# A change to a kernel

A Trainium2 kernel in raw Bass for eight cores. Each change is traced through the code before it is run; then its result is given, and at the end why.

## The inputs

The reference program's inputs, by name, type and shape, before any split over the cores:

~~~text
L0_attn_u: float32 [8, 512, 128]
L0_attn_W_in: float32 [772, 128]
L0_attn_conv_w: float32 [512, 1, 4]
L0_attn_conv_b: float32 [512]
L0_attn_W_rxbc: float32 [512, 256]
L0_attn_W_rdt: float32 [4, 256]
L0_attn_dt_bias: float32 [4]
L0_attn_A_log: float32 [4]
L0_attn_D_param: float32 [4]
L0_attn_norm_w: float32 [256]
L0_attn_W_out: float32 [128, 256]
L0_ffn_centroids: float32 [8, 128]
L0_ffn_ln_g: float32 [8, 128]
L0_ffn_ln_b: float32 [8, 128]
L0_ffn_w1: float32 [8, 512, 128]
L0_ffn_b1: float32 [8, 512]
L0_ffn_w2: float32 [8, 128, 512]
L0_ffn_b2: float32 [8, 128]
L1_attn_Wq: float32 [128, 128]
L1_attn_Wk: float32 [128, 128]
L1_attn_Wv: float32 [128, 128]
L1_ffn_cn_w1: float32 [128, 128]
L1_ffn_cn_b1: float32 [128]
L1_ffn_cn_w2: float32 [128, 64]
L1_ffn_cn_b2: float32 [64]
L1_ffn_cn_w3: float32 [64, 32]
L1_ffn_cn_b3: float32 [32]
L1_ffn_cn_w4: float32 [32, 1]
L1_ffn_cn_b4: float32 [1]
L1_ffn_gc_w1: float32 [128, 64]
L1_ffn_gc_b1: float32 [64]
L1_ffn_gc_w2: float32 [64, 32]
L1_ffn_gc_b2: float32 [32]
L1_ffn_gc_w3: float32 [32, 1]
L1_ffn_gc_b3: float32 [1]
L1_ffn_adaptive_range: float32 [1]
L2_attn_W_kqv: float32 [384, 128]
L2_ffn_gate_w: float32 [16, 128]
L2_ffn_w_gate: float32 [16, 128, 64]
L2_ffn_w_up: float32 [16, 128, 64]
L2_ffn_w_down: float32 [16, 64, 128]
L2_ffn_sw_gate: float32 [128, 64]
L2_ffn_sw_up: float32 [128, 64]
L2_ffn_sw_down: float32 [64, 128]
L3_attn_q_w: float32 [128, 128]
L3_attn_q_b: float32 [128]
L3_attn_k_w: float32 [128, 128]
L3_attn_k_b: float32 [128]
L3_attn_v_w: float32 [128, 128]
L3_attn_v_b: float32 [128]
L3_attn_out_w: float32 [128, 128]
L3_attn_out_b: float32 [128]
L3_attn_rel_embed: float32 [40, 16]
L3_attn_gru_const: float32 [1, 16, 1, 1]
L3_attn_gru_w: float32 [8, 8]
L3_attn_gru_b: float32 [8]
L3_ffn_W_exp: float32 [128, 512]
L3_ffn_b_exp: float32 [512]
L3_ffn_up_weights: float32 [9, 256, 2, 2]
L3_ffn_up_bias: float32 [512]
L3_ffn_down_weights: float32 [9, 256, 2, 2]
L3_ffn_W_con: float32 [512, 128]
L3_ffn_b_con: float32 [128]
L3_ffn_down_bias: float32 [128]
~~~

## The kernel

This version passes the check below. Parts that the changes do not touch are left out, as marked.

~~~python
from contextlib import ExitStack, contextmanager
import numpy as np
import concourse.bass as bass
from concourse import mybir
F32 = mybir.dt.float32
ACT = mybir.ActivationFunctionType
ALU = mybir.AluOpType
AX = mybir.AxisListType
P = 128
CORES = 8
NT = 512
TOK = NT
CK = TOK // P
# ... lines 14 to 23 left out
def signals(nc, *names):
    with ExitStack() as ctx:
        own = {n: ctx.enter_context(nc.semaphore(n)) for n in names}
# ... lines 27 to 34 left out
HALVES = [slice(h * TOK // 2, (h + 1) * TOK // 2) for h in range(2)]
HALF = TOK // 2
NORM = ("x_out", "n_centred", "n_squared", "n_var", "n_ln", "n_rstd", "n_out")
def norm_on_tensor(pe, s, mem, x, banks, outs_per_half):
    ps = mem["ps"]
    for h, cols in enumerate(HALVES):
# ... lines 41 to 43 left out
    for h, cols in enumerate(HALVES):
        pe.wait_ge(s["n_squared"], h + 1)
        pe.matmul(ps[banks[2 + h]][:, 0:HALF], mem["ones_mean"][:, :], mem["n_sq"][:, cols], start=True, stop=True).then_inc(s["n_var"], 1)
def norm_on_scalar(act, s, mem, banks):
    ps, sq, rs = mem["ps"], mem["n_sq"], mem["n_rs"]
    for h, cols in enumerate(HALVES):
        act.wait_ge(s["n_centred"], h + 1)
        act.activation(sq[:, cols], ps[banks[h]][:, 0:HALF], ACT.Square).then_inc(s["n_squared"], 1)
    for h, cols in enumerate(HALVES):
        act.wait_ge(s["n_var"], h + 1)
        act.activation(rs[:, cols], ps[banks[2 + h]][:, 0:HALF], ACT.Ln, bias=mem["eps"][:, 0:1]).then_inc(s["n_ln"], 1)
        act.wait_ge(s["n_ln"], h + 1)
        act.activation(rs[:, cols], rs[:, cols], ACT.Exp, scale=-0.5).then_inc(s["n_rstd"], 1)
def norm_on_vector(dve, s, mem, dst, banks):
    for h, cols in enumerate(HALVES):
        dve.wait_ge(s["n_rstd"], h + 1)
        dve.tensor_tensor(dst[:, cols], mem["ps"][banks[h]][:, 0:HALF], mem["n_rs"][:, cols], ALU.mult).then_inc(s["n_out"], 1)
NE = 8
FT = 4
NHM = 4
HF = 64
DI = NHM * HF
C_T, B_T, X_T = 0, 1, (2, 3)
PRE = (B_T, C_T, X_T[0], X_T[1])
HN = CK * NHM
BT_COLS = (CK - 1) * P
START_SWEEPS = 2
# ... lines 71 to 78 stand in the diff
        def sb(name, shape, dt=F32):
            return ctx.enter_context(nc.sbuf_tensor("l0_" + name, shape, dt))
        x0 = sb("x0", [P, TOK])
        gff = sb("gff", [P, TOK])
# ... lines 83 to 94 stand in the diff
        mix = mixture_memory(sb, pb[:, :, :].rearrange("p h c -> p (h c)"), mem, A, xn, gff)
        mix["coef_dram"] = nc.dram_tensor("moe_coef", (NE, TOK), F32, kind="Internal").ap()
        routed = prepared
        if True:
            with ExitStack() as setup:
                def own_sb(name, shape, dt=F32):
                    return setup.enter_context(nc.sbuf_tensor("l0_" + name, shape, dt))
                w_in = m["dtx"][:, :, :].rearrange("p a b -> p (a b)")[:, 0:6 * P].rearrange("p (k e) -> p k e", k=6)
                w_dt = own_sb("w_dt", [P, NHM])
                raw = [m[n][:, :, :, :].rearrange("p c h t -> p (c h t)")[:, k * (3 + TOK):(k + 1) * (3 + TOK)] for n, k in
                       (("decay", 0), ("decay", 1), ("decay", 2), ("lda_upto", 0))]
                conv_w, conv_b, vec = own_sb("conv_w", [P, 4, 4]), own_sb("conv_b", [P, 4]), own_sb("vec", [P, 4])
# ... lines 107 to 122 left out
def halved(t):
    dims = [f"d{n}" for n in range(len(t.shape) - 1)]
    flat = t[tuple(slice(None) for _ in t.shape)].rearrange(f"p {' '.join(dims)} -> p ({' '.join(dims)})")
    half = flat[:, 0:int(np.prod(t.shape[1:])) // 2].bitcast(mybir.dt.bfloat16)
# ... lines 127 to 133 left out
OWN, FROM, INTO = 0, 1, 2
UP, DOWN = 0, 1
# ... lines 136 to 146 left out
def setup_stage(nc, mem, A, x0, m, start, w, f, memory, bias_dram, signal, w_in, w_dt, raw, conv_w, conv_b, vec, w_out, w_raw, wdt_raw):
    ps = mem["ps"]
    pin, zs, xn = m["pin"], m["zs"], w["xn"]
# ... lines 150 to 153 left out
    IN_BANK = (0, 1, 2, 0, 1, 2)
    MEAN_BANK, SMALL_BANK, ROW_BANK = 4, 3, 0
    def width(side):
# ... lines 157 to 163 stand in the diff
            for n, k, side, b, st in butterfly_blocks(g):
                if k >= 2:
                    engine.wait_ge(s["mixed"], block_of(k - 2, side, b) + 1)
                scale = coef[:, side, INTO if side == UP else FROM, st, b:b + 1]
                dst = mats[:, 2 * (k % 2) + side, b, :]
                if side == UP:
                    engine.activation(dst, swap[:, st, :], ACT.Copy, scale=scale).then_inc(s["crossed_up"], 1)
                else:
                    engine.tensor_tensor(dst, swap[:, st, :], scale.to_broadcast([P, P]), ALU.mult).then_inc(s["crossed_down"], 1)
# ... lines 173 to 222 left out
        def _(pool):
            pool.memset(mem["ones_mean"][:, :], 1.0 / P).then_inc(s["set"], 1)
            pool.memset(mem["eps"][:, :], LN_EPS).then_inc(s["set"], 1)
            pool.memset(mem["ones"][:, :], 1.0).then_inc(s["set"], 1)
            pool.memset(mem["zeros"][:, :], 0.0)
            for r in raw:
                pool.memset(r[:, 0:3], 0.0).then_inc(s["raw_zero"], 1)
# ... lines 230 to 235 left out
            pool.tensor_tensor(wdt_raw[:, :, :], wdt_raw[:, :, :], vec[:, 2:4][:, :, None].to_broadcast([P, 2, NHM]), ALU.mult).then_inc(s["wdt"], 1)
            for part in range(W_PARTS):
                pool.wait_ge(s["wdt"], 2 * part + 1)
                pool.tensor_copy(m["w_rdt"][:, :, part, :], wdt_raw[:, :, :]).then_inc(s["wdt"], 1)
                if part < W_PARTS - 1:
                    pool.wait_ge(s["wdt"], 2 * part + 2)
                    pool.tensor_tensor(wdt_raw[:, :, :], wdt_raw[:, :, :], m["w_rdt"][:, :, part, :], ALU.subtract).then_inc(s["wdt"], 1)
# ... lines 243 to 254 stand in the diff
                if k >= 3:
                    pe.wait_ge(s["newest"], k - 2)
                pe.matmul(ps[IN_BANK[k]][:, :], w_in[:, k, :], xn[:, :], start=True, stop=True).then_inc(s["projected"], 1)
            def bias_row(c):
                if c == 0:
                    pe.wait_ge(s["rows_loaded"], 32)
                    pe.wait_ge(s["newest"], 4)
                else:
                    pe.wait_ge(s["row_done"], c)
                pe.matmul(ps[ROW_BANK][0:NH, :], rel_embed[:, :], onehot[:, c * 512:(c + 1) * 512], start=True, stop=True).then_inc(s["row_mm"], 1)
# ... lines 265 to 271 left out
            pe.matmul(ps[MEAN_BANK][:, :], mem["ones_mean"][:, :], xn[:, :], start=True, stop=True).then_inc(s["ln_mm"], 1)
# ... lines 273 to 312 left out
        def _(act):
            def projected(k):
# ... lines 315 to 365 left out
        def _(dve):
# ... lines 367 to 400 left out
            dve.tensor_tensor(key[:, :, :], key[:, :, :], affx[:, :, None].to_broadcast([P, CK, NE]), ALU.is_equal).then_inc(s["oh"], 1)
# ... lines 402 to 412 left out
            taps((0, 1), (1, 2))
            dve.wait_ge(s["ln_c"], 1)
            dve.wait_ge(s["ln_rs"], 1)
# ... lines 416 to 424 stand in the diff
            move(dve, 4)
            taps((2, 3), (1, 2))
            move(dve, 5)
            dve.wait_ge(s["expd"], 1)
            dve.tensor_scalar(m["a_neg"][:, :], m["a_neg"][:, :], -1.0, None, ALU.mult)
            move(dve, 6)
            dve.wait_ge(s["dt_mm"], 1)
            dve.tensor_copy(m["dt_raw"][:, :], ps[SMALL_BANK][:, 0:CK * NHM])
# ... lines 433 to 437 left out
def mixture_memory(sb, lent, mem, A, xn, gff):
    w = dict(xn=xn, gff=gff)
    at = 0
    for name, shape in (("w1", (NE, FT * P)), ("w2", (NE, FT, P)), ("cbc", (NE, TOK)), ("h", (FT, TOK))):
# ... lines 442 to 444 left out
        at += size
    w.update(
        xe=sb("xe", [P, NE, TOK]), xh=mem["ln_xc"][:, :, :].rearrange("p k t -> p (k t)"),
        sq=mem["ln_sq"][:, :, :].rearrange("p k t -> p (k t)"), rstd=mem["ln_rs"][:, :, :].rearrange("p k t -> p (k t)"),
        cent=sb("cent", [P, NE]), ln_g=sb("ln_g", [P, NE]), ln_b=sb("ln_b", [P, NE]), b1=sb("b1", [NE, FT * P]), b2=sb("b2", [P, NE]),
        rank=sb("rank", [P, CK, NE]), aff=sb("aff", [P, CK, NE]), affx=sb("affx", [P, CK]), ea=sb("ea", [P, CK, NE]), key=sb("key", [P, CK, NE]),
        coef=sb("coef", [P, CK, NE]), coefT=sb("coefT", [NE, TOK]), pickT=sb("pickT", [NE, TOK]))
    w["tmp"] = (w["sq"], w["rstd"])
    w["loads"] = [(w["cent"][:, :], A["cent"]), (w["rank"][:, :, :], A["rank"]), (w["ln_g"][:, :], A["ln_g"]), (w["ln_b"][:, :], A["ln_b"]),
                  (w["b1"][:, :], A["b1"]), (w["b2"][:, :], A["b2"]), (w["w1"][:, :, :], A["w1"]), (w["w2"][:, :, :, :], A["w2"])]
    return w
MIX_FIRST = 4
# ... lines 457 to 464 stand in the diff
    return range(first, first + FILL.get(k, {}).get(place, 0))
def finished(done):
    return [n for n in range(FT) if UPS * (n + 1) - 1 in done], [e for e in range(NE) if ALL_UPS + FT * (e + 1) - 1 in done]
def weighable(k):
    return range(max(0, units(k, "head").stop - ALL_UPS) // FT) if k in FILL else range(NE)
def newly_weighable(k):
# ... lines 471 to 478 stand in the diff
ENDING = ("diff", "worst_done", "worst_mm", "out_mm", "gated", "gate_done", "scaled", "flag_done", *NORM)
NORM_BANKS = (2, 3, 4, 5)
def recurrence(nc, mem, sweeps, out, w=None, loaded=None, routed=None, later=()):
    ps = mem["ps"]
    LAST = len(sweeps) - 1
    from_zero = w is not None
    def is_low(k):
        return "low" in sweeps[k]
    def count(name, k, i):
        if name in EXACT:
            return PER_SWEEP[name] * (sum(not is_low(q) for q in range(k)) + (1 if from_zero and name == "y_kept" else 0)) + i
        return PER_SWEEP[name] * (k - (1 if from_zero and name in FED_BACK else 0)) + i
    def chunk(c):
# ... lines 492 to 497 stand in the diff
        return a[:, c * NHM:(c + 1) * NHM][:, :, None].to_broadcast([P, NHM, HF])
    D_BANK = (0, 1, 0, 1)
    dt_bank = ps[4][:, BT_COLS:BT_COLS + W_PARTS * HN].rearrange("p (c k h) -> p c k h", c=CK, k=W_PARTS)
    small_bank = ps[4][:, BT_COLS + W_PARTS * HN:BT_COLS + (W_PARTS + 2) * HN]
    UP_BANKS = (6, 7)
    with stage(nc, *PER_SWEEP, *(MIXED if w else ()), *(ENDING if out else ())) as (block, s):
        def need(engine, name, k, i):
            engine.wait_ge(s[name], count(name, k, i))
# ... lines 506 to 514 left out
        def _(pe):
# ... lines 516 to 534 left out
            def fill(k, place):
                if w is not None:
                    for n in units(k, place):
                        unit(n)
            def sweep(k, m):
                w_r, w_rdt, Yb, av, lda, lda_upto, bT, dtx, dtxe, S, GM = (m[n] for n in (
                    "w_r", "w_rdt", "Yb", "act", "lda", "lda_upto", "bT", "dtx", "dtxe", "S", "GM"))
                fed = k or not from_zero
                parts = 1 if is_low(k) else W_PARTS if k < START_SWEEPS + 2 else W_PARTS - 1
                def turn(to, a):
# ... lines 545 to 558 stand in the diff
                    if k:
                        need(pe, "fed_back", k - 1, 2)
                    for c in range(CK):
                        for h in range(2):
                            last = pe.matmul(dt_bank[:, c, 0:parts, :], Yb[:, h, chunk(c)], w_rdt[:, h, 0:parts, :], start=(h == 0), stop=(h == 1))
                    last.then_inc(s["dt_mm"], 1)
                    feed_back(1)
                if w is not None and k == 0:
                    pe.wait_ge(loaded, 16 * (len(w["loads"]) - MIX_FIRST))
                fill(k, "head")
                need(pe, "lda_done", k, 1)
                pe.matmul(small_bank[:, 0:HN], m["after"][:, :], lda[:, :], start=True, stop=True)
                pe.matmul(small_bank[:, HN:2 * HN], m["ones"][:, :], lda[:, :], start=True, stop=True).then_inc(s["small_mm"], 1)
# ... lines 572 to 592 left out
                for j in range(2):
                    need(pe, "act_done", k, 3 + j)
                    for c in range(CK):
                        last = turn(xT_bank(c)[:, j * P:(j + 1) * P], av[:, X_T[j], chunk(c)])
# ... lines 597 to 599 left out
                fill(k, "cross")
                def chunk_state(c):
                    need(pe, "dtxe_done", k, c + 1)
                    pe.matmul(state_bank(c), bT[:, c, :], dtxe[:, c, :], start=True, stop=True).then_inc(s["st_mm"], 1)
                need(pe, "Gm_done", k, 1)
# ... lines 605 to 647 stand in the diff
                g = sweeps[LAST]["g"]
                need(pe, "y_done", LAST, 2)
                for h in range(2):
# ... lines 651 to 654 left out
                pe.transpose(ps[1][0:1, 0:P], out["worst"][:, :], mem["ident"][:, :]).then_inc(s["worst_mm"], 1)
        @block.gpsimd
        def _(pool):
            def picked_input(e):
                t = w["h"][:, e, :] if e < FT else w["tmp"][e % 2]
                pool.wait_ge(routed["t_ready"], e + 1)
                pool.tensor_tensor(w["xe"][:, e, :], w["xe"][:, e, :], t, ALU.mult).then_inc(s["xe_done"], 1)
# ... lines 662 to 668 stand in the diff
                    pool.wait_ge(s["summed"], e)
                pool.tensor_tensor(w["gff"][:, :], (w["gff"] if e else w["xn"])[:, :], w["tmp"][e % 2], ALU.add).then_inc(s["summed"], 1)
            w_raw, w_r = (w["cbc"][:, 0:2, :], sweeps[0]["w_r"]) if w is not None else (None, None)
            for k, m in enumerate(sweeps):
                need(pool, "lda_done", k, 1)
# ... lines 674 to 679 stand in the diff
                if w is not None and k == 0:
                    pool.wait_ge(routed["pick_spread"], 16)
                    for e in range(FT):
                        picked_input(e)
                    pool.tensor_tensor(w_raw, w_raw, w_r[:, 0, :, :], ALU.subtract).then_inc(s["rest"], 1)
# ... lines 685 to 688 left out
                    pool.tensor_tensor(w_r[:, 2, :, :], w_raw, w_r[:, 1, :, :], ALU.subtract).then_inc(s["rest"], 1)
# ... lines 690 to 697 left out
        def _(act):
# ... lines 699 to 701 left out
            def filled(k, place):
                if w is not None:
                    for f in finished(units(k, place))[0]:
                        hidden(f)
            def sweep(k, m):
                fed = k or not from_zero
                av, dt_w, dt_abs, small, E, t1, g, rs = (m[n] for n in ("act", "dt_w", "dt_abs", "small", "E", "t1", "g", "rs"))
                if fed:
                    need(act, "dt_pre", k, 1)
                act.activation(dt_abs[:, :], m["dtr" if fed and is_low(k) else "dt_raw"][:, :], ACT.Exp, scale=-1.0).then_inc(s["dtr_done"], 1)
                need(act, "dt_w_done", k, 4)
                act.activation(dt_abs[:, :], dt_w[:, :], ACT.Abs).then_inc(s["dt_abs_done"], 1)
                need(act, "dt_abs_done", k, 1)
                act.activation(dt_abs[:, :], dt_abs[:, :], ACT.Exp, scale=-1.0).then_inc(s["dt_exp"], 1)
                need(act, "dt_exp", k, 1)
                act.activation(dt_abs[:, :], dt_abs[:, :], ACT.Ln, bias=1.0).then_inc(s["dt_log"], 1)
                act.preload_act_table_set("silu_and_others")
                filled(k, "head")
                for n, p in enumerate(PRE):
                    if fed:
                        need(act, "pre_done", k, n + 1)
                    act.activation(av[:, p, :], (av if fed and is_low(k) else m["pin"])[:, p, :], ACT.Silu).then_inc(s["act_done"], 1)
                act.preload_act_table_set("natural_log_exp_and_others")
                need(act, "small_moved", k, 1)
                act.activation(small[:, :], small[:, :], ACT.Exp).then_inc(s["small_done"], 1)
                for c in range(CK):
                    if c == 2:
                        need(act, "bT_mm", k, 1)
                        act.activation(m["bT"][:, :, :].rearrange("p c n -> p (c n)"), ps[4][:, 0:BT_COLS], ACT.Copy).then_inc(s["bT_done"], 1)
# ... lines 731 to 739 stand in the diff
                    act.wait_ge(s["rest"], 1)
                    act.activation(sweeps[0]["w_r"][:, 1, :, :], w["cbc"][:, 0:2, :], ACT.Copy).then_inc(s["mid"], 1)
                    for e in range(FT + 2, NE):
                        act.wait_ge(s["xe_done"], e - 1)
                        hidden_input(act, w, e).then_inc(routed["t_ready"], 1)
                if w is not None and k == START_SWEEPS:
# ... lines 746 to 760 stand in the diff
                if w is not None:
                    act.preload_act_table_set("silu_and_others")
                    for h, cols in enumerate(HALVES):
                        act.wait_ge(s["gated"], h + 1)
                        act.activation(out["gate"][:, cols], out["gate"][:, cols], ACT.Silu).then_inc(s["gate_done"], 1)
# ... lines 766 to 774 stand in the diff
                dve.wait_ge(s["down_mm"], e + 1)
                dve.wait_ge(routed["spread"], 16)
                if e >= 2:
# ... lines 778 to 780 left out
            def sweep(k, m):
                fed = k or not from_zero
                pin, av, zs = m["pin"], m["act"], m["zs"]
                dtr, dt_w, dt_abs, dt, lda, dt_end, small = (m[n] for n in ("dtr", "dt_w", "dt_abs", "dt", "lda", "dt_end", "small"))
                Gm, decay, GM, lda_upto, dtx, dtxe, S, E, g, rs = (m[n] for n in ("Gm", "decay", "GM", "lda_upto", "dtx", "dtxe", "S", "E", "g", "rs"))
                low = is_low(k)
                parts = W_PARTS if k < START_SWEEPS + 2 else W_PARTS - 1
                def by_chunk(a):
                    return a[:, :].rearrange("p (c h) -> p c h", c=CK)
                if fed and low:
                    need(dve, "dt_mm", k, 1)
                    dve.tensor_tensor(by_chunk(dtr), dt_bank[:, :, 0, :], by_chunk(m["dt_raw"]), ALU.add).then_inc(s["dt_pre"], 1)
# ... lines 793 to 797 left out
                if not (fed and low):
                    dtr = m["dt_raw"]
# ... lines 800 to 825 left out
                dve.tensor_tensor(Gm[:, :, :], ps[5][:, :].rearrange("p (c t) -> p c t", c=CK), m["upto"][:, None, :].to_broadcast([P, CK, P]),
                                  ALU.mult).then_inc(s["Gm_done"], 1)
                need(dve, "small_done", k, 1)
                dve.tensor_tensor(dt_end[:, :], dt[:, :], small[:, 0:HN], ALU.mult).then_inc(s["dt_end_done"], 1)
                need(dve, "xT_mm", k, 1)
                need(dve, "dt_end_done", k, 1)
                for c in range(CK):
                    x_tok = xT_bank(c).rearrange("p (h f) -> p h f", h=NHM)
                    if c < CK - 1:
                        dve.tensor_tensor(dtxe[:, c, :].rearrange("p (h f) -> p h f", h=NHM), x_tok, per_head(dt_end, c), ALU.mult).then_inc(s["dtxe_done"], 1)
                    dve.tensor_tensor(dtx[:, c, :].rearrange("p (h f) -> p h f", h=NHM), x_tok, per_head(dt, c), ALU.mult).then_inc(s["dtx_done"], 1)
                def state(c):
                    need(dve, "st_mm", k, c + 1)
                    if c == 0:
                        dve.tensor_copy(S[:, 0, :], state_bank(0)).then_inc(s["s_done"], 1)
                    else:
                        need(dve, "s_mul", k, c)
                        dve.tensor_tensor(S[:, c, :], S[:, c, :], state_bank(c), ALU.add).then_inc(s["s_done"], 1)
                def state_decayed(c):
                    need(dve, "s_done", k, c)
                    dve.tensor_tensor(S[:, c, :].rearrange("p (h f) -> p h f", h=NHM), S[:, c - 1, :].rearrange("p (h f) -> p h f", h=NHM),
                                      per_head(small[:, HN:2 * HN], c), ALU.mult).then_inc(s["s_mul"], 1)
                def decay_times_BC(c):
# ... lines 849 to 854 stand in the diff
                decay_times_BC(1)
                state(1)
                decay_times_BC(2)
# ... lines 858 to 887 stand in the diff
                m = sweeps[LAST]
                t1, rs = m["t1"], m["rs"]
                if w is not None:
                    for e in newly_weighable(LAST + 1):
# ... lines 892 to 894 left out
                    for cols in HALVES:
                        dve.tensor_tensor(out["gate"][:, cols], out["gate"][:, cols], w["tmp"][(NE - 1) % 2][:, cols], ALU.add).then_inc(s["gated"], 1)
                dve.wait_ge(s["out_mm"], 1)
                for h, cols in enumerate(HALVES):
                    if w is not None:
                        dve.wait_ge(s["gate_done"], h + 1)
                    dve.tensor_tensor(out["scaled"][:, cols], ps[0][:, cols], out["gate"][:, cols], ALU.mult).then_inc(s["scaled"], 1)
                for h, cols in enumerate(HALVES):
                    dve.wait_ge(s["scaled"], h + 1)
                    dve.tensor_tensor(out["x1"][:, cols], out["scaled"][:, cols], out["x0"][:, cols], ALU.add).then_inc(s["x_out"], 1)
                dve.wait_ge(s["diff"], 2)
# ... lines 906 to 941 left out
TILES = NT // P
def layer1(nc, mem, x, xn, xb, W, f, stacks, all_loaded, bias_loads, lent_load):
    with ExitStack() as ctx:
        def sb(name, shape, dt=F32):
            return ctx.enter_context(nc.sbuf_tensor("l1_" + name, shape, dt))
        t = dict(
            qT=sb("qT", [P, NT]), kT=sb("kT", [P, NT]), vb=sb("vb", [P, 4, P]), sc=sb("sc", [P, TILES, NT]), PT=sb("PT", [P, TILES, TILES, P]),
            diag=sb("diag", [P, TILES, P]), nmax=sb("nmax", [P, TILES]), rsum=sb("rsum", [P, TILES]), rinv=sb("rinv", [P, TILES]),
            half=sb("half", [P, 2]), hid=sb("hid", [P, len(HALVES), HALF]), cpl=sb("cpl", [P, len(HALVES), HALF]), gm=sb("gm", [P, 1]), g1=sb("g1", [64, 1]), g2=sb("g2", [32, 1]),
# ... lines 951 to 955 left out
def attend_and_couple(nc, mem, x, xn, xb, W, f, t, stacks, all_loaded, bias_loads, lent_load):
    ps = mem["ps"]
    wq, wk, wv, cmask, gc_w1, gc_w2, gc_w3, cvec, twist = (W[k] for k in ("l1_wq", "l1_wk", "l1_wv", "cmask", "gc_w1", "gc_w2", "gc_w3", "cvec", "twist"))
    layer_w, rows = [W[n] for n in ("cn_w1", "cn_w2", "cn_w3", "cn_w4")], [P, 64, 32, P]
    qT, kT, vb, sc, PT, diag, nmax, rsum, rinv = (t[k] for k in ("qT", "kT", "vb", "sc", "PT", "diag", "nmax", "rsum", "rinv"))
    half, hid, cpl, gm, g1, g2, gt, arc, base, fixed = (t[k] for k in ("half", "hid", "cpl", "gm", "g1", "g2", "gt", "arc", "base", "fixed"))
# ... lines 962 to 1158 left out
                dve.tensor_scalar(diag[:, i, :], mem["ident"][:, :], rinv[:, i:i + 1], 0.5, ALU.mult, ALU.mult).then_inc(s["diag_done"], 1)
# ... lines 1160 to 1171 left out
                    dve.tensor_tensor(g[:, k - 1, :], g[:, k - 1, :], ps[tile_bank[k - 1]][:, 0:P], ALU.mult).then_inc(s["scaled"], 1)
# ... lines 1173 to 1201 left out
PARTS = 3
PAIRS = PARTS * PARTS
GROUPS = 4
# ... lines 1205 to 1215 left out
def cut_part(act, s, t, side, part, copy=ACT.Copy):
# ... lines 1217 to 1295 left out
def heads_on_tensor(pe, s, mem, t, stacks, signal, causal, last_bank_free=None):
    ps, vm, PT, sc = mem["ps"], t["vm"], t["PT"], t["sc"]
# ... lines 1298 to 1312 left out
    def values(m):
# ... lines 1314 to 1316 left out
        for j in range(keys):
            for c in range(GROUPS):
                cols = slice(32 * c, 32 * (c + 1))
# ... lines 1320 to 1322 left out
    for c in range(GROUPS):
        cols = slice(32 * c, 32 * (c + 1))
# ... lines 1325 to 1341 left out
        last = pe.transpose(mem["ps"][3][0:NH, i * P:(i + 1) * P], t["rinv"][:, i, :], mem["ident"][:, :])
# ... lines 1343 to 1378 left out
def heads_on_vector(dve, s, mem, t, causal, bias, gate):
    sc, gb, nmax = t["sc"], t["gb"], t["nmax"]
    n_gate = gb.shape[1]
    def gated(n):
        g, i, c, h = tile_of(n)
        if n >= n_gate:
            dve.wait_ge(s["sc_done"], n - n_gate + 1)
        dve.tensor_scalar(gb[:, n % n_gate, :], bias(h, i), gate[:, i, h:h + 1], None, ALU.mult).then_inc(s["dve_gated"], 1)
# ... lines 1387 to 1405 left out
            dve.tensor_tensor_reduce(sc[:, n % RING_TILES, 0:k], mem["ps"][SCORE_BANKS[n % NBUF]][:, 0:k], b, 1.0, 3e38, ALU.add, ALU.min,
                                     nmax[:, n:n + 1]).then_inc(s["sc_done"], 1)
# ... lines 1408 to 1413 left out
def heads16_memory(sb, causal):
    sc, gb = sb("sc", [P, RING_TILES, NT]), sb("gb", [P, 2 * GROUPS if causal else 4, NT])
    return dict(sc=sc, gb=gb, f32=sc[:, 0:2, :], vb=sc[:, 2, :].rearrange("p (j e) -> p j e", j=TILES), rb=gb[:, 0, :], rT=gb[0:NH, 1, :],
                parts=sb("parts", [P, 2, PARTS, NT], mybir.dt.bfloat16), vm=sb("vm", [P, GROUPS, TILES, P]), PT=sb("PT", [P, 2, GROUPS, TILES, P]),
                nmax=sb("nmax", [P, NH * TILES]), rsum=sb("rsum", [P, TILES, NH]), rinv=sb("rinv", [P, TILES, NH]))
def layer2(nc, mem, x, xn, xa, W, stacks, lent_loaded):
    ps = mem["ps"]
    NE, TOPK, NPAIR = 16, 8, 8
    with ExitStack() as ctx:
        def sb(name, shape, dt=F32):
            return ctx.enter_context(nc.sbuf_tensor("l2_" + name, shape, dt))
        sat, sq, ln_rs = (mem[n][:, :, :].rearrange("p k t -> p (k t)") for n in ("ln_xc", "ln_sq", "ln_rs"))
# ... lines 1426 to 1636 left out
                    dve.tensor_tensor(sq[:, CHUNKS[k]], sq[:, CHUNKS[k]], sat[:, CHUNKS[k]], ALU.mult).then_inc(s["scaled"], 1)
# ... lines 1638 to 1669 left out
    return dict(w_up=sb("w_up", [P, H3]), w_down=sb("w_down", [P, FT3, P]), hbias=sb("hbias", [P, FT3]))
# ... lines 1671 to 1683 left out
    return dict(up=up, down=down, tmp=tmp, swap=swap, mats=mats, coef=coef, rel_embed=rel_embed, onehot=onehot, rows=rows)
# ... lines 1685 to 1692 left out
def layer3(nc, mem, x, xn, W, stacks, f, pb, prepared, out):
    ps = mem["ps"]
    with ExitStack() as ctx:
        def sb(name, shape, dt=F32):
            return ctx.enter_context(nc.sbuf_tensor("l3_" + name, shape, dt))
# ... lines 1698 to 1708 left out
        def bias(h, i):
# ... lines 1710 to 1845 left out
                    dve.tensor_tensor(sat[:, CHUNKS[k]], sat[:, CHUNKS[k]], fout[:, CHUNKS[k]], ALU.mult).then_inc(s["scaled"], 1)
# ... lines 1847 to 1884 left out
def columns(v, n):
    return v.reshape(n, P).T
def shared_memory(nc, ctx, A):
    def sb(name, shape, dt=F32):
        return ctx.enter_context(nc.sbuf_tensor(name, shape, dt))
    mem = dict(
        ps=[ctx.enter_context(nc.psum_tensor(f"bank{i}", [P, 512], F32)) for i in range(8)],
        ident=sb("ident", [P, P]), centre=sb("centre", [P, P]), ones=sb("ones", [P, P]), ones_mean=sb("ones_mean", [P, P]), eps=sb("eps", [P, 1]),
# ... lines 1893 to 1902 left out
        mem = shared_memory(nc, ctx, A)
# ... lines 1904 to 1941 left out
~~~

## The check

Each version is built for the chip and then run in the instruction-level simulator with its race detector on. The run must end, and the outputs must be finite and agree with the reference within bounds. A version can fail by a data race, a semaphore race, a deadlock, NaN or inf, wrong values, a read of memory that it has not written, or a refusal by the build. The simulator fills memory that was never written with NaN and refuses most reads of bytes that still belong to an earlier tile.

## Change 1, to the kernel above

~~~diff
--- before.py
+++ after.py
@@ -71,8 +71,8 @@
 SWEEPS = 5
 W_PARTS = 3
 SETTLED = 2.0 ** -13
-START_BUFFERS = ("act", "bT", "GM", "lda_upto", "dtx", "dtxe", "S", "t1")
-START_WEIGHTS = ("lda", "d_diag", "upto", "after", "ident", "ones")
+START_BUFFERS = ("lda_rep", "act", "bT", "GM", "lda_upto", "dtx", "dtxe", "S", "t1")
+START_WEIGHTS = ("lda", "upto", "after", "ident", "ones")
 BF16 = mybir.dt.bfloat16
 def layer0(nc, mem, A, x1, xn, f, pb, bias_dram, prepared, later):
     with ExitStack() as ctx:
@@ -83,12 +83,12 @@
         w_out = sb("w_out", [P, 2, P])
         m = dict(
             w_r=sb("w_r", [P, W_PARTS, 2, 4 * P], BF16), w_rdt=sb("w_rdt", [P, 2, W_PARTS, NHM], BF16), Yb=sb("Yb", [P, 2, 1 + TOK], BF16), dtb=sb("dtb", [P, CK * NHM]), a_neg=sb("a_neg", [P, CK * NHM]),
-            d_diag=sb("d_diag", [P, 2, P]), upto=sb("upto", [P, P]), after=sb("after", [P, P]),
+            d_skip=sb("d_skip", [P, 2]), upto=sb("upto", [P, P]), after=sb("after", [P, P]),
             zs=sb("zs", [P, 2, TOK]), pin=sb("pin", [P, 4, TOK]), dt_raw=sb("dt_raw", [P, CK * NHM]), Y=sb("Y", [P, 2, TOK]),
             act=sb("act", [P, 4, TOK]), bT=sb("bT", [P, CK - 1, P]), Gm=sb("Gm", [P, CK, P]), decay=sb("decay", [P, CK, NHM, P]),
             GM=sb("GM", [P, CK, NHM, P]), lda_upto=sb("lda_upto", [P, CK, NHM, P]), dtx=sb("dtx", [P, CK, DI]), dtxe=sb("dtxe", [P, CK - 1, DI]),
             S=sb("S", [P, CK - 1, DI]), E=sb("E", [P, 2, TOK]), t1=sb("t1", [P, 2, TOK]), g=sb("g", [P, 2, TOK]), rs=sb("rs", [P, TOK]),
-            small=sb("small", [P, 2 * CK * NHM]), **{k: sb(k, [P, CK * NHM]) for k in ("dtr", "dt_w", "dt_abs", "dt", "lda", "dt_end")})
+            lda_rep=sb("lda_rep", [P, HN - NHM, HF]), small=sb("small", [P, 2 * CK * NHM]), **{k: sb(k, [P, CK * NHM]) for k in ("dtr", "dt_w", "dt_abs", "dt", "lda", "dt_end")})
         m["ident"], m["ones"] = mem["ident"], mem["ones"]
         start = dict(m, low=True, **{k: sb("start_" + k, list(m[k].shape), BF16) for k in START_WEIGHTS}, **{k: halved(m[k]) for k in START_BUFFERS})
         flag, worst = sb("flag", [1, 1], mybir.dt.int32), sb("worst", [P, 1])
@@ -157,7 +157,7 @@
         return P + 1 if side == UP else P
     with stage(nc, *NORM, "x_loaded", "centre_loaded", "ident_loaded", "down_loaded", "swap_loaded", "up_loaded", "rows_loaded", "in_loaded", "mixer_loaded", "set",
                "crossed_up", "crossed_down", "mixed", "moved", "across", "scaled_across", "row_mm", "row_done",
-               "raw_zero", "expd", "scaled", "diag", "projected", "dt_mm", "moved_in", "newest", "conv", "ln_mm", "ln_c", "ln_sq", "ln_ln", "ln_rs", "xh_done",
+               "raw_zero", "expd", "scaled", "projected", "dt_mm", "moved_in", "newest", "conv", "ln_mm", "ln_c", "ln_sq", "ln_ln", "ln_rs", "xh_done",
                "aff_mm", "a1", "ea_done", "a2", "mx", "eq", "k2", "oh", "coef_done", "pick_mm", "ct_mm", "wdt", "z_done") as (block, s):
         crossed = ("crossed_up", "crossed_down")
         def make_mats(engine, g):
@@ -243,12 +243,9 @@
             make_mats(pool, 5)
             for g in range(7, GROUPS_OF_BLOCKS, 2):
                 make_mats(pool, g)
-            pool.wait_ge(s["diag"], 2)
             pool.wait_ge(s["ident_loaded"], 16)
             pool.wait_ge(s["set"], 3)
             starting_weights(pool, m, start)
-            pool.wait_ge(s["row_mm"], 2)
-            pool.memset(m["E"][:, :, 0:P], 0.0)
         @block.tensor
         def _(pe):
             def project(k):
@@ -416,9 +413,8 @@
             dve.tensor_tensor(w["xh"], w["xh"], w["rstd"], ALU.mult).then_inc(s["xh_done"], 1)
             move(dve, 3)
             dve.wait_ge(s["mixer_loaded"], LOADED)
-            dve.wait_ge(s["ident_loaded"], 16)
+            dve.tensor_copy(m["d_skip"][:, :], vec[:, 0:2])
             for h in range(2):
-                dve.tensor_scalar(m["d_diag"][:, h, :], mem["ident"][:, :], vec[:, h:h + 1], None, ALU.mult).then_inc(s["diag"], 1)
                 dve.tensor_scalar(w_raw[:, h, :], w_raw[:, h, :], vec[:, 2 + h:3 + h], None, ALU.mult).then_inc(s["scaled"], 1)
                 dve.tensor_scalar(w_out[:, h, :], w_out[:, h, :], vec[:, 2 + h:3 + h], None, ALU.mult)
             taps((2, 3), (0,))
@@ -457,8 +453,9 @@
 UPS = NE + 1
 ALL_UPS = FT * UPS
 UNITS = ALL_UPS + NE * FT
-FILL = {0: dict(cross=1, own=4, tail=3, after=4), 1: dict(head=1, cross=2, own=4, tail=3, after=4), 2: dict(head=1, tail=3, after=6),
-        3: dict(tail=3, after=4), 4: dict(head=1, tail=3, after=4), 5: dict(head=1, tail=3, after=4), 6: dict(head=1, tail=3, after=5)}
+FILL = {0: dict(cross=1, own=3, tail=4, after=2), 1: dict(head=2, cross=2, own=2, tail=4, after=2), 2: dict(head=3, cross=1, own=1, tail=3, after=1),
+        3: dict(head=3, cross=1, own=1, tail=3, after=1), 4: dict(head=3, cross=1, own=1, tail=3, after=1), 5: dict(head=3, cross=1, own=1, tail=3, after=1),
+        6: dict(head=3, cross=1, own=1, tail=3, after=2)}
 PLACES = ("head", "cross", "own", "tail", "after")
 def units(k, place):
     first = sum(FILL.get(i, {}).get(q, 0) for i in range(k + 1) for q in PLACES if i < k or PLACES.index(q) < PLACES.index(place))
@@ -471,8 +468,8 @@
     return weighable(k)[len(weighable(k - 1)) if k else 0:]
 PER_SWEEP = dict(dt_mm=1, pre_mm=4, dt_sum=1, dt_pre=1, pre_done=4, dtr_done=1, act_done=4, g_mm=1, bT_mm=1, bT_done=1, xT_mm=1, dt_w_done=4,
                  dt_abs_done=1, dt_exp=1, dt_log=1, dt_done=1, lda_done=1, small_mm=1, small_moved=1, small_done=1, upto_done=4,
-                 d_mm=4, decay_done=4, Gm_done=1, GM_done=4, dtx_done=4, dt_end_done=1, dtxe_done=3, e_mm=2, E_done=2, st_mm=3, s_mul=2,
-                 s_done=3, intra_mm=2, inter_mm=1, t_mul=2, t_add=2, g_done=2, sq_done=2, ms_mm=1, ln_done=1, rs_done=1, y_done=2, fed_back=2, y_kept=2)
+                 rep_done=1, d_mm=4, decay_done=4, Gm_done=1, GM_done=4, dtx_done=4, dt_end_done=1, dtxe_done=3, e_mm=2, E_done=2, st_mm=3, s_mul=2,
+                 s_done=3, intra_mm=2, inter_mm=2, t_mul=2, skip_done=2, t_add=2, g_done=2, sq_done=2, ms_mm=2, ln_done=2, rs_done=2, y_done=2, fed_back=2, y_kept=2)
 EXACT = ("dt_sum", "y_done", "y_kept")
 FED_BACK = ("dt_mm", "pre_mm", "dt_pre", "pre_done")
 MIXED = ("rest", "mid", "xe_done", "up_mm", "h_done", "down_mm", "weighted", "summed")
@@ -492,6 +489,15 @@
         return slice(c * P, (c + 1) * P)
     def xT_bank(c):
         return ps[2 + c // 2][:, (c % 2) * DI:(c % 2 + 1) * DI]
+    def own_bank(q, j):
+        return ps[q][:, j * HALF:(j + 1) * HALF]
+    def past_bank(q, c, j):
+        at = j * HALF + (c - 2 * q) * P
+        return ps[2 + q][:, at:at + P]
+    def past(q):
+        columns = ps[2 + q][:, :].rearrange("p (j t) -> p j t", j=2)
+        return columns[:, :, P:] if q == 0 else columns
+    PAST = (slice(P, HALF), slice(HALF, TOK))
     def state_bank(c):
         return ps[4 if c == 1 else 5][:, 0:DI]
     def per_head(a, c):
@@ -545,14 +551,15 @@
                     if is_low(k):
                         return pe.matmul(to, a, m["ident"][:, :], start=True, stop=True)
                     return pe.transpose(to, a, m["ident"][:, :])
-                def feed_back(h):
+                def feed_back(q):
                     if k:
-                        need(pe, "fed_back", k - 1, h + 1)
+                        need(pe, "fed_back", k - 1, q + 1)
                     for n, p in enumerate(PRE):
-                        for part in range(parts):
-                            last = pe.matmul(ps[n][:, :], w_r[:, part, h, p * P:(p + 1) * P], Yb[:, h, 0:TOK],
-                                             start=(h == 0 and part == 0), stop=(h == 1 and part == parts - 1), skip_group_check=True)
-                        if h:
+                        for h in range(2):
+                            for part in range(parts):
+                                last = pe.matmul(ps[n][:, HALVES[q]], w_r[:, part, h, p * P:(p + 1) * P], Yb[:, h, HALVES[q]],
+                                                 start=(h == 0 and part == 0), stop=(h == 1 and part == parts - 1), skip_group_check=True)
+                        if q:
                             last.then_inc(s["pre_mm"], 1)
                 if fed:
                     feed_back(0)
@@ -605,43 +612,47 @@
                 need(pe, "bT_done", k, 1)
                 chunk_state(0)
                 chunk_state(1)
-                need(pe, "dtx_done", k, CK)
-                for j in range(2):
-                    for c in range(1, CK):
-                        for i in range(2):
-                            head = c * NHM + 2 * j + i
-                            last = pe.matmul(ps[2 + j][HF * i:HF * (i + 1), chunk(c)], lda[:, head:head + 1].to_broadcast([P, HF]), m["upto"][:, :],
-                                             start=True, stop=True)
+                need(pe, "rep_done", k, 1)
+                for q in range(2):
+                    need(pe, "dtx_done", k, 2 * q + 2)
+                    for c in range(max(1, 2 * q), 2 * q + 2):
+                        for j in range(2):
+                            heads = slice((c - 1) * NHM + 2 * j, (c - 1) * NHM + 2 * j + 2)
+                            last = pe.matmul(past_bank(q, c, j), m["lda_rep"][:, heads, :].rearrange("p h f -> p (h f)"), m["upto"][:, :], start=True, stop=True)
                     last.then_inc(s["e_mm"], 1)
                 need(pe, "s_done", k, 1)
                 chunk_state(2)
-                def own_chunks(j):
-                    need(pe, "decay_done", k, 3 + j)
-                    for h in (2 * j, 2 * j + 1):
-                        half = slice(HF * (h % 2), HF * (h % 2 + 1))
-                        pe.matmul(ps[j][half, :], m["d_diag"][:, j, half], av[:, X_T[j], :], start=True, stop=False, skip_group_check=True)
-                    if j == 0:
-                        fill(k, "own")
-                    for c in range(CK):
+                def own_chunks(q):
+                    need(pe, "decay_done", k, 3 + q)
+                    for c in range(2 * q, 2 * q + 2):
                         need(pe, "GM_done", k, c + 1)
-                        for h in (2 * j, 2 * j + 1):
-                            last = pe.matmul(ps[j][HF * (h % 2):HF * (h % 2 + 1), chunk(c)], dtx[:, c, h * HF:(h + 1) * HF], GM[:, c, h, :],
-                                             start=False, stop=True, skip_group_check=True)
+                        for h in range(NHM):
+                            at = slice((c - 2 * q) * P, (c - 2 * q + 1) * P)
+                            last = pe.matmul(own_bank(q, h // 2)[HF * (h % 2):HF * (h % 2 + 1), at], dtx[:, c, h * HF:(h + 1) * HF], GM[:, c, h, :],
+                                             start=True, stop=True, skip_group_check=True)
                     last.then_inc(s["intra_mm"], 1)
+                def past_chunks(q):
+                    need(pe, "E_done", k, q + 1)
+                    for c in range(max(1, 2 * q), 2 * q + 2):
+                        need(pe, "s_done", k, c)
+                        for j in range(2):
+                            last = pe.matmul(past_bank(q, c, j), S[:, c - 1, j * P:(j + 1) * P], av[:, C_T, chunk(c)], start=True, stop=True)
+                    last.then_inc(s["inter_mm"], 1)
+                def mean_square(q):
+                    need(pe, "sq_done", k, q + 1)
+                    need(pe, "s_done", k, q + 2)
+                    for j in range(2):
+                        last = pe.matmul(ps[4 + q][:, 0:HALF], m["ones"][:, :], m["t1"][:, j, HALVES[q]], start=(j == 0), stop=(j == 1))
+                    last.then_inc(s["ms_mm"], 1)
                 own_chunks(0)
-                need(pe, "E_done", k, 2)
-                for c in range(1, CK):
-                    need(pe, "s_done", k, c)
-                    for j in range(2):
-                        last = pe.matmul(ps[2 + j][:, chunk(c)], S[:, c - 1, j * P:(j + 1) * P], av[:, C_T, chunk(c)], start=True, stop=True)
-                last.then_inc(s["inter_mm"], 1)
+                past_chunks(0)
+                fill(k, "own")
                 own_chunks(1)
+                past_chunks(1)
                 fill(k, "tail")
-                for j in range(2):
-                    need(pe, "sq_done", k, j + 1)
-                    last = pe.matmul(ps[4][:, :], m["ones"][:, :], m["t1"][:, j, :], start=(j == 0), stop=(j == 1))
-                last.then_inc(s["ms_mm"], 1)
+                mean_square(0)
                 fill(k, "after")
+                mean_square(1)
             for k, m in enumerate(sweeps):
                 sweep(k, m)
             if True:
@@ -662,7 +673,8 @@
             def keep(k, j):
                 need(pool, "fed_back", k, j + 1)
                 need(pool, "y_kept", k, 0)
-                pool.tensor_tensor(sweeps[k]["Y"][:, j, :], sweeps[k]["Y"][:, j, :], sweeps[k]["Yb"][:, j, 1:], ALU.add).then_inc(s["y_kept"], 1)
+                cols = HALVES[j]
+                pool.tensor_tensor(sweeps[k]["Y"][:, :, cols], sweeps[k]["Y"][:, :, cols], sweeps[k]["Yb"][:, :, 1 + cols.start:1 + cols.stop], ALU.add).then_inc(s["y_kept"], 1)
             def add_expert(e):
                 pool.wait_ge(s["weighted"], e + 1)
                 if e:
@@ -674,6 +686,7 @@
                 for c in range(CK):
                     pool.tensor_tensor(m["lda_upto"][:, c, :, :], m["upto"][:, None, :].to_broadcast([P, NHM, P]),
                                        m["lda"][:, c * NHM:(c + 1) * NHM][:, :, None].to_broadcast([P, NHM, P]), ALU.mult).then_inc(s["upto_done"], 1)
+                pool.tensor_copy(m["lda_rep"][:, :, :], m["lda"][:, NHM:][:, :, None].to_broadcast([P, HN - NHM, HF])).then_inc(s["rep_done"], 1)
                 if k and not is_low(k - 1):
                     for j in range(2):
                         keep(k - 1, j)
@@ -731,9 +744,9 @@
                     need(act, "d_mm", k, c + 1)
                     act.activation(m["decay"][:, c, :, :].rearrange("p h t -> p (h t)"), ps[D_BANK[c]][:, :], ACT.Exp).then_inc(s["decay_done"], 1)
                 filled(k, "cross")
-                for j in range(2):
-                    need(act, "e_mm", k, j + 1)
-                    act.activation(E[:, j, P:], ps[2 + j][:, P:], ACT.Exp).then_inc(s["E_done"], 1)
+                for q in range(2):
+                    need(act, "e_mm", k, q + 1)
+                    act.activation(E[:, :, PAST[q]], past(q), ACT.Exp).then_inc(s["E_done"], 1)
                 if w is not None and k == 0:
                     for e in range(FT, FT + 2):
                         hidden_input(act, w, e).then_inc(routed["t_ready"], 1)
@@ -746,15 +759,14 @@
                     for j in range(2):
                         act.activation(m["Y"][:, j, :], m["Yb"][:, j, 1:], ACT.Copy).then_inc(s["y_kept"], 1)
                 filled(k, "own")
-                for j in range(2):
-                    need(act, "g_done", k, j + 1)
-                    act.activation(t1[:, j, :], g[:, j, :], ACT.Square).then_inc(s["sq_done"], 1)
-                filled(k, "tail")
-                need(act, "ms_mm", k, 1)
-                act.activation(rs[:, :], ps[4][:, :], ACT.Ln, bias=mem["eps"][:, 0:1], scale=1.0 / DI).then_inc(s["ln_done"], 1)
-                need(act, "ln_done", k, 1)
-                act.activation(rs[:, :], rs[:, :], ACT.Exp, scale=-0.5).then_inc(s["rs_done"], 1)
-                filled(k, "after")
+                for q, cols in enumerate(HALVES):
+                    need(act, "g_done", k, q + 1)
+                    act.activation(t1[:, :, cols], g[:, :, cols], ACT.Square).then_inc(s["sq_done"], 1)
+                    filled(k, "after" if q else "tail")
+                    need(act, "ms_mm", k, q + 1)
+                    act.activation(rs[:, cols], ps[4 + q][:, 0:HALF], ACT.Ln, bias=mem["eps"][:, 0:1], scale=1.0 / DI).then_inc(s["ln_done"], 1)
+                    need(act, "ln_done", k, q + 1)
+                    act.activation(rs[:, cols], rs[:, cols], ACT.Exp, scale=-0.5).then_inc(s["rs_done"], 1)
             for k, m in enumerate(sweeps):
                 sweep(k, m)
             if True:
@@ -766,9 +778,9 @@
                     act.preload_act_table_set("natural_log_exp_and_others")
                 norm_on_scalar(act, s, mem, NORM_BANKS)
                 t1, Yb = sweeps[LAST]["t1"], sweeps[LAST]["Yb"]
-                for j in range(2):
-                    act.wait_ge(s["diff"], j + 1)
-                    act.activation(Yb[:, j, 1:], t1[:, j, :], ACT.Copy).then_inc(s["fed_back"], 1)
+                for q, cols in enumerate(HALVES):
+                    act.wait_ge(s["diff"], q + 1)
+                    act.activation(Yb[:, :, 1 + cols.start:1 + cols.stop], t1[:, :, cols], ACT.Copy).then_inc(s["fed_back"], 1)
         @block.vector
         def _(dve):
             def weigh(e):
@@ -849,6 +861,40 @@
                     need(dve, "decay_done", k, c + 1)
                     dve.tensor_tensor(GM[:, c, :, :], decay[:, c, :, :], Gm[:, c, :][:, None, :].to_broadcast([P, NHM, P]), ALU.mult).then_inc(s["GM_done"], 1)
                 need(dve, "Gm_done", k, 1)
+                def with_skip(q):
+                    need(dve, "intra_mm", k, q + 1)
+                    for j in range(2):
+                        last = dve.scalar_tensor_tensor(g[:, j, HALVES[q]], av[:, X_T[j], HALVES[q]], m["d_skip"][:, j:j + 1], own_bank(q, j), ALU.mult, ALU.add)
+                    last.then_inc(s["skip_done"], 1)
+                def past_added(q):
+                    cols = PAST[q]
+                    need(dve, "inter_mm", k, q + 1)
+                    need(dve, "E_done", k, q + 1)
+                    dve.tensor_tensor(E[:, :, cols], past(q), E[:, :, cols], ALU.mult).then_inc(s["t_mul"], 1)
+                    need(dve, "skip_done", k, q + 1)
+                    need(dve, "t_mul", k, q + 1)
+                    dve.tensor_tensor(g[:, :, cols], g[:, :, cols], E[:, :, cols], ALU.add).then_inc(s["t_add"], 1)
+                def gated(q):
+                    cols = HALVES[q]
+                    need(dve, "t_add", k, q + 1)
+                    dve.tensor_tensor(g[:, :, cols], g[:, :, cols], zs[:, :, cols], ALU.mult).then_inc(s["g_done"], 1)
+                def fed_back(q):
+                    cols = HALVES[q]
+                    after = slice(1 + cols.start, 1 + cols.stop)
+                    scale = rs[:, cols][:, None, :].to_broadcast([P, 2, HALF])
+                    need(dve, "rs_done", k, q + 1)
+                    need(dve, "g_done", k, q + 1)
+                    if low:
+                        dve.tensor_tensor(m["Yb"][:, :, after], g[:, :, cols], scale, ALU.mult).then_inc(s["fed_back"], 1)
+                    else:
+                        dve.tensor_tensor(g[:, :, cols], g[:, :, cols], scale, ALU.mult).then_inc(s["y_done"], 1)
+                        need(dve, "y_done", k, q + 1)
+                        need(dve, "y_kept", k, 0)
+                        if k < LAST:
+                            dve.tensor_tensor(m["Yb"][:, :, after], g[:, :, cols], m["Y"][:, :, cols], ALU.subtract).then_inc(s["fed_back"], 1)
+                        else:
+                            need(dve, "ms_mm", k, q + 1)
+                            dve.tensor_tensor(m["t1"][:, :, cols], g[:, :, cols], m["Y"][:, :, cols], ALU.subtract).then_inc(s["diff"], 1)
                 state(0)
                 decay_times_BC(0)
                 state_decayed(1)
@@ -858,30 +904,14 @@
                 state_decayed(2)
                 decay_times_BC(3)
                 state(2)
-                need(dve, "inter_mm", k, 1)
-                for j in range(2):
-                    need(dve, "E_done", k, j + 1)
-                    dve.tensor_tensor(E[:, j, P:], ps[2 + j][:, P:], E[:, j, P:], ALU.mult).then_inc(s["t_mul"], 1)
-                for j in range(2):
-                    need(dve, "intra_mm", k, j + 1)
-                    need(dve, "t_mul", k, j + 1)
-                    dve.tensor_tensor(g[:, j, :], E[:, j, :], ps[j][:, :], ALU.add).then_inc(s["t_add"], 1)
-                    need(dve, "t_add", k, j + 1)
-                    dve.tensor_tensor(g[:, j, :], g[:, j, :], zs[:, j, :], ALU.mult).then_inc(s["g_done"], 1)
-                need(dve, "rs_done", k, 1)
-                for j in range(2):
-                    need(dve, "g_done", k, j + 1)
-                    if low:
-                        dve.tensor_tensor(m["Yb"][:, j, 1:], g[:, j, :], rs[:, :], ALU.mult).then_inc(s["fed_back"], 1)
-                    else:
-                        dve.tensor_tensor(g[:, j, :], g[:, j, :], rs[:, :], ALU.mult).then_inc(s["y_done"], 1)
-                        need(dve, "y_done", k, j + 1)
-                        need(dve, "y_kept", k, 0)
-                        if k < LAST:
-                            dve.tensor_tensor(m["Yb"][:, j, 1:], g[:, j, :], m["Y"][:, j, :], ALU.subtract).then_inc(s["fed_back"], 1)
-                        else:
-                            need(dve, "ms_mm", k, 1)
-                            dve.tensor_tensor(m["t1"][:, j, :], g[:, j, :], m["Y"][:, j, :], ALU.subtract).then_inc(s["diff"], 1)
+                with_skip(0)
+                past_added(0)
+                gated(0)
+                with_skip(1)
+                past_added(1)
+                gated(1)
+                fed_back(0)
+                fed_back(1)
             for k, m in enumerate(sweeps):
                 sweep(k, m)
             if True:
~~~

### Trace

1. Hunks in order.
 - START_BUFFERS gains `lda_rep`; START_WEIGHTS loses `d_diag`.
 - `d_skip` [P,2] replaces `d_diag`; `lda_rep` [P,12,64] is new.
 - Semaphore `diag` goes.
 - Pool drops the waits on `diag` and `row_mm` and the memset of E.
 - DVE copies `vec[:, 0:2]` into `d_skip` and drops `ident_loaded`.
 - FILL is rewritten.
 - PER_SWEEP gains `rep_done` and `skip_done`; `inter_mm`, `ms_mm`, `ln_done` and `rs_done` become 2.
 - `own_bank`, `past_bank`, `past` and `PAST` split banks 0 to 3 by token half.
 - `feed_back` goes by half.
 - PE's cross, own, past and mean-square parts go by half, with banks 4 and 5 for the mean squares.
 - Pool's `keep` goes by half, and Pool writes `lda_rep`.
 - ACT's E, Square, Ln and Exp, and the last copies, go by half.
 - DVE gets `with_skip`, `past_added`, `gated`, `fed_back`.

2. `lda_rep`. HN=16 and NHM=4, so it holds 12 heads of 64. `heads` for c=1, j=0 is 0:2, and for c=3, j=1 it is 10:12. The flattened stationary operand has 128 columns, so head 2j+i lands on partitions 64i to 64i+63, as before. Pool writes it after `lda_done`, and PE waits `need(pe, "rep_done", k, 1)`. The next sweep's write needs that sweep's `lda_done`, which follows `fed_back`, hence `inter_mm`, hence these reads. Closed.

3. Removed E memset. Are columns 0:128 of E still read? `PAST[0]` is 128:256 and `PAST[1]` is 256:512. Chunk 0 of g comes only from `with_skip`, and `gated(0)` follows `t_add`. No printed recurrence line reads E below 128.

4. `with_skip` operands: in0 is `av` in SBUF, the pointer scalar `d_skip` is fp32 in SBUF, and in1 is `own_bank` in PSUM. The Trainium skill's PSUM page allows one PSUM tensor input to a VectorE instruction, and there is one. `d_skip` is written in the setup stage, after the `mixer_loaded` wait.

5. Banks. Own chunks of q=0 go to bank 0 after `decay_done` 3, by which time ACT has read chunks 0 and 2 there. q=1 goes to bank 1 after `decay_done` 4. The e matmuls of q=0 write bank 2 after `dtx_done` 2, the last read of xT chunks 0 and 1; q=1 writes bank 3 after `dtx_done` 4. `past_chunks(q)` overwrites bank 2+q only after `E_done` q+1. DVE reads banks 0 and 2 while PE is in 1 and 3. No two engines meet in a bank.

6. Mean squares. `mean_square(0)` writes bank 4 after `s_done` 2, when `state(1)` has read it. `mean_square(1)` writes bank 5 after `s_done` 3. The next use of bank 4 by `dt_mm` waits for `fed_back` 2, which follows `rs_done` 2. Each accumulation group has its own bank. Closed.

7. Feedback. q=0 writes Yb 1:257 and PE reads 0:256; q=1 writes 257:513 and PE reads 256:512. PE's early `feed_back(0)` writes banks 0 to 3 after `fed_back` 1. DVE issues `with_skip(1)` and `past_added(1)` before that, and `gated(1)` waits for `t_add` 2. ACT's read of bank 3 precedes `past_chunks(1)`. The second half's `start=True` clears bits only after each first-half group is complete.

8. FILL totals. UPS=9, ALL_UPS=36, UNITS=68. New sums are 10, 12, 9, 9, 9, 9, 10, which is 68. Up groups end at units 8 (k0 after), 17 (k1 tail), 26 (k2 own) and 35 (k3 own). ACT's `filled` calls sit at matching places, `filled(k, "after" if q else "tail")` included.

9. Does the weighing keep up with the down units? Expert e's down units are 36+4e to 39+4e. `weighable(k)` counts only units before `units(k, "head").stop`, and `newly_weighable(k)` names what DVE may weigh in sweep k. Before the change k=4 began at unit 43 with head 43, so `weighable(4)` was (44-36)//4 = 2, experts 0 and 1. Expert 3 began at unit 48 in k=4's `after`, with expert 1 already due in that sweep. For k=5, `weighable` was 4 and experts 4 and 5 began there; for k=6 it was 6 and experts 6 and 7 began. The old table always kept e-2 due by the sweep in which e starts.

10. The same with the new table. k=4 begins at 10+12+9+9 = 40: head 40 to 42, cross 43, own 44, tail 45 to 47, after 48. `weighable(4)` is (43-36)//4 = 1, only expert 0. `weighable(3)` is 0, since head.stop is 34. Expert 1 ends at unit 43, one past the head, so its weighing falls to k=5. Expert 2 starts at unit 44 and takes expert 0's place. Expert 3 starts at unit 48, in `fill(4, "after")`.

11. Where can expert 3's sum go? A [P,512] fp32 output fills one bank, and banks 0 to 5 belong to the recurrence (`own_bank`, `past_bank`, dt, small, state, mean squares). That leaves `UP_BANKS = (6, 7)`. At unit 48 these hold expert 1, unweighed, and expert 2. `weigh(e)` begins at `dve.wait_ge(s["down_mm"], e + 1)`, so weighing frees a bank. The body of `unit` is left out; a correct one has to wait for `weighted` of expert 1, count 2, before unit 48.

12. Following that wait. PE stops in `fill(4, "after")`, which now stands before `mean_square(1)`. ACT then waits for `ms_mm` 2 of k=4 and never gives `rs_done` 2. DVE reaches `fed_back(1)` and stops at `need(dve, "rs_done", k, q + 1)`. DVE gets to `weigh(1)` only in sweep 5, where `newly_weighable(5)` is 1 to 3. PE waits on DVE, DVE on ACT, ACT on PE: a closed ring. The old order put `ms_mm` before `after`, and its table had expert 1 due anyway.

13. If the omitted unit had no such wait, unit 48 would overwrite expert 1's unread sum instead. The old table's exact fit to a two-deep ring favours the wait.

14. Remaining places. k=6's head unit 60 starts expert 6 and needs expert 4, weighed in k=6; the placement of that call is left out. `starting_weights` is left out, so whether it names `d_diag` cannot be told. SBUF grows by about 1.5 KiB and the total cannot be formed.

15. Weighing: the dataflow by halves closes. The fault is in the schedule: unit 48 sits in sweep 4 while expert 1 is weighed only in sweep 5. With the bank wait this stops on every schedule, so a deadlock is forecast, with an overwritten sum in bank 6 or 7 as the lesser alternative.

Verdict before the run: it deadlocks (chance of passing: 10 in 100).

### Result

The version deadlocked.

~~~text
DeadlockException: Deadlock detected!
simulate(): machine quiescent with 22 timeline(s) still parked — deadlock:
  core 0 I-1587: parked on SemWait { wait: SyncWait { sync_type: semaphore, id: 218, ant_name: Some("weighted"), wait_mode: sem_ge_imm, wait_value: Some(2), wait_reg: None }, receive_overhead_ns: 12 }
  core 0 I-1992: parked on SemWait { wait: SyncWait { sync_type: semaphore, id: 181, ant_name: Some("lda_done"), wait_mode: sem_ge_imm, wait_value: Some(6), wait_reg: None }, receive_overhead_ns: 35 }
  core 0 I-2281: parked on SemWait { wait: SyncWait { sync_type: semaphore, id: 206, ant_name: Some("ms_mm"), wait_mode: sem_ge_imm, wait_value: Some(10), wait_reg: None }, receive_overhead_ns: 8 }
[cut]
~~~

## Trying a fix

Steps 10 to 12 found it: `weighted` 2 is PE before unit 48, `ms_mm` 10 is ACT in sweep 4, and `lda_done` 6 is Pool in sweep 5. The new `FILL` leaves `weighable(4)` at 1. Unit 60 likely risks the same in `head`.

~~~diff
--- before.py
+++ after.py
@@ -455,6 +455,6 @@
 UNITS = ALL_UPS + NE * FT
 FILL = {0: dict(cross=1, own=3, tail=4, after=2), 1: dict(head=2, cross=2, own=2, tail=4, after=2), 2: dict(head=3, cross=1, own=1, tail=3, after=1),
-        3: dict(head=3, cross=1, own=1, tail=3, after=1), 4: dict(head=3, cross=1, own=1, tail=3, after=1), 5: dict(head=3, cross=1, own=1, tail=3, after=1),
-        6: dict(head=3, cross=1, own=1, tail=3, after=2)}
+        3: dict(head=3, cross=1, own=1, tail=3, after=1), 4: dict(head=4, own=1, tail=3, after=1), 5: dict(head=3, own=2, tail=3, after=1),
+        6: dict(head=2, own=3, tail=3, after=2)}
 PLACES = ("head", "cross", "own", "tail", "after")
 def units(k, place):
~~~

Sweep 4's head now ends at unit 43, so experts 0 and 1 are due there. Sweeps 5 and 6 keep two each, as before the change. Experts 2, 4 and 6 start in `own`, behind `GM_done`, which DVE gives after its weighing. The total stays 68 and sweeps 0 to 3 are untouched. The risk is a race or wrong value in the last sweeps or the ending, which the stop hid; most of that dataflow closes in print. Chance of passing: 77 in 100.

The patched version passed the check.

The run confirms that the redistributed `FILL` removes the deadlock and that the check finds no other fault in the patched version, which was not run on a chip. It cures the fault by schedule, adding no wait. It gives up the `cross` fills of sweeps 4 to 6 and one `head` unit of sweep 6. That unit 60 was at risk, and that DVE weighs before `GM_done`, rests on left-out lines; no run tested moving unit 60 alone.

## Why change 1 failed

The code gives the rule: a queue stops at its `wait_ge`, so an expert may start only where the weighing it waits for can be reached without anything that PE has queued after the expert's first unit. Before the change, the old `FILL` made expert e-2 due by the sweep in which e starts, and `ms_mm` stood before `after`. A chip would be expected to hang too (not run): the Trainium skill's page on debugging hangs lists unsatisfiable semaphore waits as a cause.

The trace in hindsight. Steps 10 to 12 decided it, and their numbers recount correctly, as do step 8's sums. Step 11 rested on the left-out body of `unit`; the `weighted` wait in the message settles that the wait exists, which disposes of step 13's alternative. Pool's `add_expert(1)` waits for the same count, but Pool is the queue parked at `lda_done` 6: PE cannot be there while `ms_mm` is short of 10, so the queue parked at `weighted` 2 is PE. The pass settles step 14's doubts about `starting_weights` and the SBUF total. Its sweep 6 doubt is not met in the patched version: unit 60 starts expert 6 in `own`, with expert 4 due in that sweep. Whether it would have stopped in `head` was not tested.

To carry over. When a change redistributes interleaved work units over sweeps or moves a fill ahead of a matmul that others wait for, recompute for each expert the sweep in which it starts and the sweep in which the expert whose weighing it waits for becomes due, and check that this weighing does not itself sit behind the blocked matmul.
